# A change to a kernel

A Trainium2 kernel in raw Bass. Each change is traced through the code before it is run; then its result is given, and at the end why.

## The inputs

The reference program's inputs, by name, type and shape:

~~~text
L0_attn_x: float32 [2, 2048, 256]
L0_attn_Wq: float32 [256, 256]
L0_attn_Wk: float32 [256, 256]
L0_attn_Wv: float32 [256, 256]
L0_attn_Wg: float32 [256, 256]
L0_attn_Wo: float32 [256, 256]
L0_attn_Wb: float32 [256, 16]
L0_attn_Wa: float32 [256, 16]
L0_attn_dt_bias: float32 [16]
L0_attn_A_log: float32 [16]
L0_attn_norm_w: float32 [16]
L0_ffn_w_gate: int32 [768, 256]
L0_ffn_w_up: int32 [768, 256]
L0_ffn_w_down: int32 [256, 768]
L1_attn_Lambda_real: float32 [128]
L1_attn_Lambda_imag: float32 [128]
L1_attn_C_real: float32 [256, 128]
L1_attn_C_imag: float32 [256, 128]
L1_attn_param_D: float32 [256]
L1_attn_gamma: float32 [256]
L1_attn_beta: float32 [256]
L1_ffn_weights: float32 [256, 256]
L1_ffn_scale: float32 [256]
L1_ffn_bias: float32 [256]
~~~

## The kernel

This version passes the check below. Parts that the changes do not touch are left out, as marked.

~~~python
from contextlib import ExitStack
import concourse.bass as bass
from concourse import mybir
F32 = mybir.dt.float32
F32R = mybir.dt.float32r
I32 = mybir.dt.int32
ALU = mybir.AluOpType
ACT = mybir.ActivationFunctionType
AX_X = mybir.AxisListType.X
P = 128
DM = 256
KD = DM // P
HID = 768
MH = HID // P
NH, HD, CH = 16, 16, 64
G2 = NH * HD // P
BLK = 4
SLOT_LAG = 5
TWO_PI_A = 6.28125
TWO_PI_B = 6.283185307179586 - 6.28125
N_CONST = 6 * P + 8 + 2
ROUND = 12582912.0
class Engine:
    def __init__(self, name, sem):
        self.name, self.sem, self.count, self.queue, self.seen = name, sem, 0, [], {}
    def wait(self, *tokens):
        for sem, value in [t for t in tokens if t is not None]:
            if self.seen.get(id(sem), 0) < value:
                self.seen[id(sem)] = value
                self.queue.append(lambda eng, s=sem, v=value: eng.wait_ge(s, v))
    def put(self, issue, *tokens, signal=True):
        self.wait(*tokens)
        if not signal:
            self.queue.append(issue)
            return None
        self.count += 1
        self.queue.append(lambda eng, s=self.sem: issue(eng).then_inc(s, 1))
        return (self.sem, self.count)
    def replay(self, eng):
        for step in self.queue:
            step(eng)
def alternate(tasks):
    tasks = list(tasks)
    while tasks:
        for task in list(tasks):
            if next(task, "end") == "end":
                tasks.remove(task)
def build(nc, io, n_tiles, tiles_per_seq, stop_after=99):
    NT, TB = n_tiles, tiles_per_seq
    NBLK = NT // BLK
    ctx = ExitStack()
    with ctx:
        def sem(name):
            return ctx.enter_context(nc.semaphore(name))
        def sb(name, cols, dt=F32):
            return ctx.enter_context(nc.sbuf_tensor(name, [P, cols], dt))
        pe, act, dve, pool, sp = (Engine(n, sem(f"{n}_done")) for n in ("pe", "act", "dve", "pool", "sp"))
        bank = [ctx.enter_context(nc.psum_tensor(f"bank{i}", [P, 512], F32)) for i in range(8)]
        X_sb = sb("X", NT * DM)
        X = X_sb[:].rearrange("p (t d) -> p t d", t=NT)
        stats = sb("ln_stats", 6 * BLK)
        mean_var = sb("ln_mean_var", 2 * NT)
        MV = mean_var[:].rearrange("p (t two) -> p t two", two=2)
# ... lines 64 to 67 left out
        upto = consts[:, P:2 * P]
        after = consts[:, 2 * P:3 * P]
        before = consts[:, 3 * P:4 * P]
        head_diag = consts[:, 4 * P:5 * P]
        head_rows = consts[:, 5 * P:5 * P + 8]
# ... lines 73 to 92 left out
        def take(cols):
            taken[0] += 1
            return lent[0].enter_context(nc.sbuf_tensor(f"lent{taken[0]}", [P, cols], F32))[:]
        all_engines = (pe, act, dve, pool, sp)
        dma_tokens = []
        def load(name, dst, src, *tokens):
            s = sem(name)
            sp.wait(*tokens)
            sp.queue.append(lambda eng: eng.dma_start(dst, src).then_inc(s, 16))
            dma_tokens.append((s, 16))
            return (s, 16)
        def phase():
            now = [(e.sem, e.count) for e in (pe, act, dve, pool) if e.count] + list(dma_tokens)
            for e in all_engines:
                e.wait(*now)
            lent[0].close()
            lent[0] = ExitStack()
        def copy_act(dst, src, *tok):
            return act.put(lambda e: e.activation(dst, src, ACT.Copy), *tok)
        def copy(dst, src, *tok):
            return dve.put(lambda e: e.tensor_copy(dst, src), *tok)
        def tt(eng, dst, a, b, op, *tok):
            return eng.put(lambda e: e.tensor_tensor(dst, a, b, op), *tok)
        def ts(eng, dst, a, s1, s2, op0, op1, *tok):
            if op1 is None:
                return eng.put(lambda e: e.tensor_scalar(dst, a, s1, None, op0), *tok)
            return eng.put(lambda e: e.tensor_scalar(dst, a, s1, s2, op0, op1), *tok)
        def stt(dst, a, s, b, op0, op1, *tok):
            return dve.put(lambda e: e.scalar_tensor_tensor(out=dst, in0=a, scalar=s, in1=b, op0=op0, op1=op1), *tok)
        def activate(dst, src, func, *tok, scale=1.0):
            return act.put(lambda e: e.activation(dst, src, func, scale=scale), *tok)
        def mm(dst, lhsT, rhs, *tok, start=True, stop=True, signal=True):
            return pe.put(lambda e: e.matmul(dst, lhsT, rhs, start=start, stop=stop), *tok, signal=signal)
        def turn(dst, src, *tok, signal=True):
            return pe.put(lambda e: e.transpose(dst, src, ident), *tok, signal=signal)
        def bcast_last(ap, n):
            a = ap.shape[1]
            return ap.unsqueeze(2).to_broadcast([ap.shape[0], a, n])
        def bcast_mid(ap, n):
            return ap.unsqueeze(1).to_broadcast([ap.shape[0], n, ap.shape[1]])
        def inverse_sqrt(dst, src, times, eps, work, *tok):
            n = dst.shape[1]
            v, y, t = (work[:, k * n:(k + 1) * n] for k in range(3))
            d = ts(dve, v, src, times, eps, ALU.mult, ALU.add, *tok)
            a = activate(y, v, ACT.Ln, d)
            a = activate(y, y, ACT.Exp, a, scale=-0.5)
            d = tt(dve, t, y, y, ALU.mult, a)
            d = tt(dve, t, t, v, ALU.mult, d)
            d = ts(dve, t, t, -0.5, 1.5, ALU.mult, ALU.add, d)
            return tt(dve, dst, y, t, ALU.mult, d)
        stat_free = [None] * BLK
        def tile_stats(t, *tok):
            s = stats[:, 6 * (t % BLK):6 * (t % BLK) + 6]
            d = dve.put(lambda e: e.bn_stats(s, X[:, t, :]), *tok)
            return dve.put(lambda e: e.bn_aggr(MV[:, t, :], s), d)
        def norm_factors(*tok):
            norm_ready[0] = inverse_sqrt(rstd[:], MV[:, :, 1], 1.0, 1e-5, newton[:], *tok)
            return norm_ready[0]
        norm_ready = [None]
        def normalize(dst, t, *tok):
            return ts(dve, dst, X[:, t, :], MV[:, t, 0:1], rstd[:, t:t + 1], ALU.subtract, ALU.mult, norm_ready[0], *tok)
        def split(hi, lo, src, *tok):
            a = copy_act(hi.bitcast(F32R), src, *tok)
            return a, tt(dve, lo.bitcast(F32R), src, hi, ALU.subtract, a)
        const_in = load("consts_in", consts[:], io["consts"])
        x_in = []
        x_tiles = io["x"].rearrange("(t p) d -> p t d", p=P)
        for b in range(NBLK):
            x_in.append(load(f"x_in{b}", X[:, BLK * b:BLK * b + BLK, :], x_tiles[:, BLK * b:BLK * b + BLK, :]))
        def integer_weights(name, dst, src, rows):
            n = dst.shape[1]
            raw = take(n)
            got = load(name + "_in", raw.bitcast(I32).rearrange("p (k n) -> p k n", k=rows),
                       src.rearrange("(k p) n -> p k n", p=P))
            return pool.put(lambda e: e.tensor_copy(dst.bitcast(F32R), raw.bitcast(I32)), got)
# ... lines 168 to 200 left out
        while w < P:
            R, I = pow_re[:, 1:1 + w], pow_im[:, 1:1 + w]
# ... lines 203 to 244 left out
        taps_dram = nc.dram_tensor("taps_scratch", (DM, 2 * P), F32, kind="Internal")
# ... lines 246 to 249 left out
        def transposed_block(b, xn, xn_free, tbanks, tbank_free):
            for j in range(BLK):
                d = normalize(xn[:, j * DM:(j + 1) * DM], BLK * b + j, xn_free if j == 0 else None)
            for k in range(KD):
                for j in range(BLK):
                    p = turn(tbanks[k][:, j * P:(j + 1) * P], xn[:, j * DM + k * P:j * DM + (k + 1) * P],
                             d, tbank_free[k] if j == 0 else None, signal=(j == BLK - 1))
            return p
        def swiglu_ffn():
# ... lines 259 to 261 left out
            XT = [[[take(512) for _ in range(KD)] for _ in range(2)] for _ in range(2)]
            H = [[take(MH * 512) for _ in range(2)] for _ in range(2)]
            S = [take(512) for _ in range(3)]
# ... lines 265 to 271 left out
            def prepare(b):
                s = b % 2
                p = transposed_block(b, xn, free["xn"], tbank, free["t"])
                free["xn"] = p
                out = []
                for k in range(KD):
                    hi, lo = split(XT[s][0][k], XT[s][1][k], tbank[k][:], p, free["XT"][s])
                    free["t"][k] = lo
                ready[b] = lo
# ... lines 281 to 327 left out
        def binary_ffn(last=False):
            norm_factors(st_last[0])
            xn = take(BLK * DM)
            XT = [[[take(512) for _ in range(KD)] for _ in range(2)] for _ in range(2)]
            Y = [take(DM) for _ in range(3)]
# ... lines 333 to 336 left out
            def prepare(b):
                s = b % 2
                p = transposed_block(b, xn, free["xn"], tbank, free["t"])
                free["xn"] = p
                for k in range(KD):
                    hi, lo = split(XT[s][0][k], XT[s][1][k], tbank[k][:], p, free["XT"][s])
                    free["t"][k] = lo
                ready[b] = lo
# ... lines 345 to 373 left out
        def delta_attention():
            QKVG = 4 * DM
# ... lines 376 to 387 left out
            NG = NT * NH
# ... lines 389 to 392 left out
            XT = [take(512) for _ in range(KD)]
# ... lines 394 to 432 left out
            sfree = [None, None]
            for t in range(NT):
                for g in range(G2):
                    i = t * G2 + g
                    d = copy(spread[i % 2].rearrange("p (h d) -> p h d", h=8),
                             bcast_last(adec[:, t * NH + 8 * g:t * NH + 8 * g + 8], HD), d, sfree[i % 2])
                    p = mm(bank[2][:, 2 * i:2 * i + 2], spread[i % 2], chunk_rows, d)
                    sfree[i % 2] = p
            a = activate(egl, bank[2][:, 0:G2 * NT * 2], ACT.Exp, p)
            phase()
            lent[0] = mark
            def two(cols):
                return [take(cols) for _ in range(2)]
            sq = take(512)
            ssq, rs_qk, nw_work = take(32), two(32), take(96)
            Kn, Qn, Kb = two(DM), two(DM), take(DM)
            FT = two(3 * DM)
            PY0 = two(NH * 160)
            Kd = two(2 * DM)
            Qg, gate_f = two(DM), two(DM)
            gtmp = take(DM)
            UW = two(2 * DM)
            Oin, Qeff = two(DM), two(DM)
            DU, KX, QX = take(512), take(512), take(512)
            AT = two(512)
            Qm = [[take(512) for _ in range(2)] for _ in range(2)]
            PY = [[take(4 * 160) for _ in range(2)] for _ in range(2)]
            QT2 = take(G2 * 2 * P).rearrange("p (g c n) -> p g c n", g=G2, c=2)
            MT = take(512)
            St = [[take(P) for _ in range(2)] for _ in range(G2)]
            o_sb, o_sq, o_ss, o_rs, o_work = take(DM), take(DM), take(NH), take(NH), take(3 * NH)
            oT = take(DM)
            z0 = pool.put(lambda e: e.memset(QT2, 0.0))
            misc_free = [None, None]
            misc_n = [0]
            def misc():
                i = misc_n[0] % 2
                misc_n[0] += 1
                return 6 + i, misc_free[i]
            def release(i, tok):
                misc_free[i - 6] = tok
            tile_ready, group_ready = {}, {}
            tile_read = {}
            def hs(ap):
                return ap.rearrange("p (h d) -> p h d", d=HD)
            def prepare(t):
                s = t % 2
                old = tile_read.get(t - 2, ())
                gcol = slice(t * NH, (t + 1) * NH)
                d = normalize(xn_t, t, xn_free[0])
                bi, fr = misc()
                for k in range(KD):
                    p = turn(bank[bi][:, k * P:(k + 1) * P], xn_t[:, k * P:(k + 1) * P], d, fr, signal=(k == KD - 1))
                xn_free[0] = p
                xt_ready = copy_act(xT_t, bank[bi][:, 0:DM], p, xT_free[0])
                release(bi, xt_ready)
                yield
                bi, fr = misc()
                for k in range(KD):
                    p = mm(bank[bi][:], xT_t[:, k * P:(k + 1) * P], w_in[:, k, 0:512], fr, xt_ready,
                           start=(k == 0), stop=(k == 1), signal=(k == 1))
                qk = bank[bi][:].rearrange("p (n d) -> p n d", d=HD)
                a = activate(sq, bank[bi][:], ACT.Square, p, sq_free[0])
                d = dve.put(lambda e: e.tensor_reduce(ssq, sq.rearrange("p (n d) -> p n d", d=HD), AX_X, ALU.add), a)
                sq_free[0] = d
                yield
                bj, fr = misc()
                for k in range(KD):
                    p2 = mm(bank[bj][:], xT_t[:, k * P:(k + 1) * P], w_in[:, k, 512:1024], fr,
                            start=(k == 0), stop=(k == 1), signal=(k == 1))
                xT_free[0] = p2
                d = inverse_sqrt(rs_qk[s], ssq, 1.0, 1e-6, nw_work, d, *old)
                d = ts(dve, rs_qk[s][:, 0:NH], rs_qk[s][:, 0:NH], 0.25, None, ALU.mult, None, d)
                yield
                dq = tt(dve, hs(Qn[s]), qk[:, 0:NH, :], bcast_last(rs_qk[s][:, 0:NH], HD), ALU.mult, d, *old)
                dk = tt(dve, hs(Kn[s]), qk[:, NH:, :], bcast_last(rs_qk[s][:, NH:], HD), ALU.mult, d, *old)
                release(bi, dk)
                py = PY0[s].rearrange("p (h n) -> p h n", n=160)
                dv = tt(dve, py[:, :, P:P + HD], hs(bank[bj][:, 0:DM]), bcast_last(beta[:, gcol], HD), ALU.mult, p2, *old)
                yield
                g = tt(pool, hs(Kb), hs(Kn[s]), bcast_last(beta[:, gcol], HD), ALU.mult, dk, kb_free[0])
                g2 = tt(pool, py[:, :, P + HD:], hs(Kb), bcast_last(eg[:, gcol], HD), ALU.mult, g, *old)
                a = activate(gate_f[s], bank[bj][:, DM:], ACT.Exp, p2, dv, *old, scale=-1.0)
                d = ts(dve, gate_f[s], gate_f[s], 1.0, None, ALU.add, None, a)
                d = dve.put(lambda e: e.reciprocal(gate_f[s], gate_f[s]), d)
                d = tt(dve, gate_f[s], gate_f[s], bank[bj][:, DM:], ALU.mult, d)
                release(bj, d)
                gw = tt(pool, gate_f[s], gate_f[s], nw_row, ALU.mult, d)
                yield
                gq = tt(pool, hs(Qg[s]), hs(Qn[s]), bcast_last(eg[:, gcol], HD), ALU.mult, dq, *old)
                kd = tt(pool, hs(Kd[s][:, 0:DM]), hs(Kn[s]), bcast_last(ekd[:, gcol], HD), ALU.mult, dk, *old)
                kd = ts(pool, Kd[s][:, DM:], Kd[s][:, 0:DM], chunk_rows[:, 1:2], None, ALU.mult, None, kd)
                kd = ts(pool, Kd[s][:, 0:DM], Kd[s][:, 0:DM], chunk_rows[:, 0:1], None, ALU.mult, None, kd)
                yield
                bi, fr = misc()
                for i, src in enumerate((Kn[s], Kb)):
                    for k in range(G2):
                        p = turn(bank[bi][:, (2 * i + k) * P:(2 * i + k + 1) * P], src[:, k * P:(k + 1) * P], fr, dk, g,
                                 signal=(i == 1 and k == 1))
                kb_free[0] = p
                a = copy_act(FT[s][:, 0:512], bank[bi][:], p, *old)
                release(bi, a)
                yield
                bi, fr = misc()
                for k in range(G2):
                    p = turn(bank[bi][:, k * P:(k + 1) * P], Qn[s][:, k * P:(k + 1) * P], fr, dq, signal=(k == 1))
                a = copy_act(FT[s][:, 512:768], bank[bi][:, 0:DM], p, *old)
                release(bi, a)
                tile_ready[t] = (a, g2, gw, gq, kd, dv)
                yield
            sq_free, kb_free, xn_free, xT_free = [None], [None], [None], [None]
            xn_t, xT_t = take(DM), take(DM)
            shared = {"DU": None, "KX": None, "QX": None}
            slot_free = [[None] * 3, [None] * 3]
            at_free = [None, None]
            def solve(t, grp, slot):
                s, g = t % 2, grp // 2
                bq, b0, b1 = bank[3 * slot], bank[3 * slot + 1], bank[3 * slot + 2]
                f = slot_free[slot]
                ready = tile_ready[t]
                hcol = slice(t * NH + 4 * grp, t * NH + 4 * grp + 4)
                rows = head_rows[:, 4 * (grp % 2):4 * (grp % 2) + 4]
                v4 = lambda ap: ap.rearrange("p (h n) -> p h n", h=4)
                Em, Es = PY[slot][1][:, 0:512], Qm[slot][1]
                KT, KbT, QT = (FT[s][:, i * DM + g * P:i * DM + (g + 1) * P] for i in range(3))
                gd = tt(pool, v4(DU), bcast_mid(upto, 4), bcast_last(adec[:, hcol], P), ALU.mult, shared["DU"])
                gk = tt(pool, v4(KX), bcast_mid(KbT, 4), bcast_last(rows, P), ALU.mult, shared["KX"], *ready)
                dq = tt(dve, v4(QX), bcast_mid(QT, 4), bcast_last(rows, P), ALU.mult, shared["QX"], *ready)
                pd = mm(bq[:], after, DU, gd, f[0])
                shared["DU"] = pd
                a = activate(Em, bq[:], ACT.Exp, pd, f[1])
                pk = mm(b0[:], KT, KX, gk, f[1])
                pq = mm(b1[:], KT, QX, dq, f[2])
                shared["KX"], shared["QX"] = pk, pq
                ge = tt(pool, v4(Es), v4(Em), bcast_mid(before, 4), ALU.mult, a, f[1])
                gm = tt(pool, v4(Em), v4(Em), bcast_mid(upto, 4), ALU.mult, ge)
                yield
                Q = Qm[slot][0]
                d = tt(dve, Q, b0[:], Es, ALU.mult, pk, ge, at_free[slot])
                da = tt(dve, AT[slot], b1[:], Em, ALU.mult, pq, gm, at_free[slot])
                for h in range(4):
                    p = turn(bq[:, h * P:(h + 1) * P], Q[:, h * P:(h + 1) * P], d, a, signal=(h == 3))
                py = PY0[s][:, grp * 640:(grp + 1) * 640].rearrange("p (h n) -> p h n", n=160)
                dp = copy_act(py[:, :, 0:P], v4(bq[:]), p, *tile_read.get(t - 2, ()))
                dqr = d
                dy = da
                yield
                for lev in range(3):
                    Qn_, PYn = Qm[slot][(lev + 1) % 2], PY[slot][lev % 2].rearrange("p (h n) -> p h n", n=160)
                    for h in range(4):
                        bk = (b0, b1)[h // 2]
                        p1 = mm(bk[:, (h % 2) * 160:(h % 2) * 160 + 160], Q[:, h * P:(h + 1) * P], py[:, h, :],
                                dp, dqr, dy, signal=(h == 3))
                    for h in range(4):
                        p2 = mm(bq[:, h * P:(h + 1) * P], py[:, h, 0:P], Q[:, h * P:(h + 1) * P], signal=(h == 3))
                    for i, bk in enumerate((b0, b1)):
                        src = bk[:, 0:320].rearrange("p (h n) -> p h n", n=160)
                        dp = copy_act(PYn[:, 2 * i:2 * i + 2, 0:P], src[:, :, 0:P], p1)
                        dy = tt(dve, PYn[:, 2 * i:2 * i + 2, P:], src[:, :, P:], py[:, 2 * i:2 * i + 2, P:], ALU.add, p1, dp)
                    dqr = copy(Qn_, bq[:], p2)
                    Q, py = Qn_, PYn
                    yield
                last = PY[slot][1].rearrange("p (h n) -> p h n", n=160)
                for h in range(4):
                    p1 = mm(b0[:, h * 32:h * 32 + 32], Q[:, h * P:(h + 1) * P], py[:, h, P:], dy, dqr, signal=(h == 3))
                for h in range(4):
                    p2 = mm(bq[:, h * P:(h + 1) * P], py[:, h, 0:P], Q[:, h * P:(h + 1) * P], dp, signal=(h == 3))
                ps0 = b0[:, 0:P].rearrange("p (h n) -> p h n", n=32)
                dy = tt(dve, last[:, :, P:], ps0, py[:, :, P:], ALU.add, p1)
                Qn_ = Qm[slot][0]
                dqr = copy(Qn_, bq[:], p2)
                Q = Qn_
                yield
                for h in range(4):
                    p1 = mm(b1[:, h * 32:h * 32 + 32], Q[:, h * P:(h + 1) * P], last[:, h, P:], dy, dqr, signal=(h == 3))
                ps1 = b1[:, 0:P].rearrange("p (h n) -> p h n", n=32)
                Y5 = PY[slot][0].rearrange("p (h n) -> p h n", n=160)
                dy = tt(dve, Y5[:, :, P:], ps1, last[:, :, P:], ALU.add, p1)
                yield
                for h in range(4):
                    p1 = mm(b0[:, h * 32:h * 32 + 32], Q[:, h * P:(h + 1) * P], Y5[:, h, P:], dy, signal=(h == 3))
                dz = copy(last[:, :, P:], ps0, p1)
                yield
                for h in range(4):
                    p1 = mm(b1[:, h * 32:h * 32 + 32], Q[:, h * P:(h + 1) * P], last[:, h, P:], dz, signal=(h == 3))
                uw = UW[s].rearrange("p (w h d) -> p h w d", w=2, h=NH)[:, 4 * grp:4 * grp + 4]
                dy = tt(dve, uw, b1[:, 0:P].rearrange("p (h w d) -> p h w d", w=2, d=HD),
                        Y5[:, :, P:].rearrange("p h (w d) -> p h w d", w=2), ALU.add, p1, *tile_read.get(t - 2, ()))
                dy2 = tt(dve, Y5[:, :, 0:32], ps1, Y5[:, :, P:], ALU.add, p1)
                yield
                for h in range(4):
                    p1 = mm(b0[:, h * 32:h * 32 + 32], AT[slot][:, h * P:(h + 1) * P], Y5[:, h, 0:32], dy2, da, signal=(h == 3))
                at_free[slot] = p1
                hsl = slice(grp * 64, grp * 64 + 64)
                old = tile_read.get(t - 2, ())
                d1 = dve.put(lambda e: e.tensor_copy(hs(Oin[s][:, hsl]), ps0[:, :, 0:HD]), p1, *old)
                d2 = tt(dve, hs(Qeff[s][:, hsl]), hs(Qg[s][:, hsl]), ps0[:, :, HD:], ALU.subtract, p1, *old)
                f[0], f[1], f[2] = dqr, d2, dy2
                group_ready[(t, grp)] = d2
                yield
            s_tok = [None] * G2
            qt_free, mt_free, o_free, oT_free = [z0] * G2, [None], [None], [None]
            def scan(t):
                s = t % 2
                done = [group_ready[(t, g)] for g in range(4)]
                seq_start = t % TB == 0
                U, W = UW[s][:, 0:DM], UW[s][:, DM:]
                bi, fr = misc()
                for g in range(G2):
                    p = turn(bank[bi][:, g * P:(g + 1) * P], Qeff[s][:, g * P:(g + 1) * P], fr, *done, signal=(g == G2 - 1))
                for c in range(2):
                    v = bank[bi][:, 0:DM].rearrange("p (g n) -> p g n", g=G2)
                    a = copy_act(QT2[:, :, c, c * CH:(c + 1) * CH], v[:, :, c * CH:(c + 1) * CH], p, *qt_free)
                release(bi, a)
                yield
                bi, fr = misc()
                kd2 = Kd[s].rearrange("p (c n) -> p c n", c=2)
                for g in range(G2):
                    p = mm(bank[bi][:, g * DM:(g + 1) * DM], W[:, g * P:(g + 1) * P], kd2[:, :, g * P:(g + 1) * P],
                           fr, *done, *tile_ready[t], signal=(g == G2 - 1))
                d = tt(dve, MT.rearrange("p (n m) -> p n m", n=4), bank[bi][:].rearrange("p (n m) -> p n m", n=4),
                       bcast_mid(head_diag, 4), ALU.mult, p, mt_free[0])
                release(bi, d)
                for i in range(4):
                    c = (t * G2 + i // 2) * 2 + i % 2
                    dm = stt(MT[:, i * P:(i + 1) * P], ident, egl[:, c:c + 1], MT[:, i * P:(i + 1) * P],
                             ALU.mult, ALU.subtract, d)
                yield
                if seq_start:
                    for g in range(G2):
                        s_tok[g] = dve.put(lambda e, g=g: e.memset(St[g][0], 0.0), s_free[g])
                bo, fro = misc()
                bu, fru = misc()
                for c in range(2):
                    for g in range(G2):
                        cur, nxt = St[g][c], St[g][1 - c]
                        u = bank[bu][:, (2 * g + c) * P:(2 * g + c + 1) * P]
                        mm(u, Kd[s][:, c * DM + g * P:c * DM + (g + 1) * P], U[:, g * P:(g + 1) * P], fru,
                           *([u_tok[0]] if u_tok[0] else []), stop=False, signal=False)
                        p = mm(u, MT[:, (2 * g + c) * P:(2 * g + c + 1) * P], cur, dm, s_tok[g], start=False)
                        s_new = tt(dve, nxt if c == 0 else S_end[g], u, head_diag, ALU.mult, p, s_free[g], s_end_free[g])
                        s_hold[(g, c)] = (s_tok[g], cur)
                        s_tok[g] = s_new
                        u_tok[0] = s_new
                    yield
                for g in range(G2):
                    o = bank[bo][:, g * P:(g + 1) * P]
                    mm(o, QT2[:, g, 0, :], St[g][0], fro, a, s_hold[(g, 0)][0], stop=False, signal=False)
                    p = mm(o, QT2[:, g, 1, :], St[g][1], s_hold[(g, 1)][0], start=False)
                    qt_free[g] = p
                    s_free[g] = p
                u_tok[0] = None
                release(bu, s_tok[G2 - 1])
                mt_free[0] = p
                for g in range(G2):
                    s_tok[g] = pool.put(lambda e, g=g: e.tensor_copy(St[g][0], S_end[g]), s_tok[g], p)
                    s_end_free[g] = s_tok[g]
                yield
                d = tt(dve, o_sb, bank[bo][:, 0:DM], Oin[s], ALU.add, p, o_free[0])
                release(bo, d)
                g_ = tt(pool, o_sq, o_sb, o_sb, ALU.mult, d)
                dr = dve.put(lambda e: e.tensor_reduce(o_ss, hs(o_sq), AX_X, ALU.add), g_)
                dr = inverse_sqrt(o_rs, o_ss, 1.0 / HD, 1e-5, o_work, dr)
                yield
                d = tt(dve, hs(o_sb), hs(o_sb), bcast_last(o_rs, HD), ALU.mult, dr)
                g_ = tt(pool, o_sb, o_sb, gate_f[s], ALU.mult, d)
                tile_read[t] = (g_, p, d)
                bi, fr = misc()
                for g in range(G2):
                    p = turn(bank[bi][:, g * P:(g + 1) * P], o_sb[:, g * P:(g + 1) * P], fr, g_, signal=(g == G2 - 1))
                o_free[0] = p
                a = copy_act(oT, bank[bi][:, 0:DM], p, oT_free[0])
                release(bi, a)
                yield
                bi, fr = misc()
                for k in range(KD):
                    p = mm(bank[bi][:, 0:DM], oT[:, k * P:(k + 1) * P], w_out[:, k, :], a, fr,
                           start=(k == 0), stop=(k == KD - 1), signal=(k == KD - 1))
                oT_free[0] = p
                d = tt(dve, X[:, t, :], bank[bi][:, 0:DM], X[:, t, :], ALU.add, p)
                release(bi, d)
                st_last[0] = tile_stats(t, d)
                yield
            S_end = [take(P) for _ in range(G2)]
            s_free, s_end_free, s_hold, u_tok = [None] * G2, [None] * G2, {}, [None]
            def solves(slot):
                for _ in range(SLOT_LAG * slot):
                    yield
                for t in range(NT):
                    while t not in tile_ready:
                        yield
                    for grp in (slot, slot + 2):
                        yield from solve(t, grp, slot)
            def around():
                yield from prepare(0)
                yield from prepare(1)
                for t in range(NT):
                    while any((t, g) not in group_ready for g in range(4)):
                        yield
                    yield from scan(t)
                    if t + 2 < NT:
                        yield from prepare(t + 2)
            alternate([solves(0), solves(1), around()])
            phase()
        def state_space():
            n0 = norm_factors(st_last[0])
            U = take(NT * DM).rearrange("p (t d) -> p t d", t=NT)
            CPG = 16
            T = [take(CPG * P) for _ in range(4)]
            S = [[take(2 * DM) for _ in range(2)] for _ in range(NT // TB)]
            Z = [take(2 * DM) for _ in range(2)]
            W = [take(2 * DM) for _ in range(2)]
# ... lines 745 to 748 left out
            def load_toeplitz(i):
                r = i % 4
                sp.wait(t_free[r])
                src = bass.AP(tensor=taps_dram, offset=i * CPG * 2 * P + 1, ap=[[1, P], [2 * P, CPG], [1, P]])
                sp.queue.append(lambda eng: eng.dma_start(T[r].rearrange("p (h l) -> p h l", h=CPG), src).then_inc(t_sem[r], 16))
                return (t_sem[r], 16 * (i // 4 + 1))
# ... lines 755 to 843 left out
def constants():
    import numpy as np
    i = np.arange(P)
    same = (i[:, None] // CH) == (i[None, :] // CH)
    parts = [np.eye(P), (i[:, None] <= i[None, :]) & same, (i[:, None] > i[None, :]) & same,
             (i[:, None] < i[None, :]) & same, (i[:, None] // HD) == (i[None, :] // HD),
             (i[:, None] // HD) == np.arange(8)[None, :], (i[:, None] // CH) == np.arange(2)[None, :],
             np.eye(P)[::-1]]
    return np.concatenate([np.asarray(p, np.float32) for p in parts], axis=1)
_RENAMED = {"w_gate": "L0_ffn_w_gate", "w_up": "L0_ffn_w_up", "w_down": "L0_ffn_w_down", "w_bin": "L1_ffn_weights",
# ... lines 854 to 858 left out
_TRANSPOSED = ("w_gate", "w_up", "w_down", "w_bin", "C_re", "C_im")
def kernel(_stop=99, _launch=None, **inputs):
# ... lines 861 to 865 left out
    B, L, D = x.shape
# ... lines 867 to 872 left out
    io = {n: nc.dram_tensor(f"in_{n}", a.shape, mybir.dt.from_np(a.dtype), kind="ExternalInput").ap()
          for n, a in arrays.items()}
    io["out"] = nc.dram_tensor("out", (B * L, D), F32, kind="ExternalOutput").ap()
# ... lines 876 to 882 left out
~~~

## The check

Each version is built for the chip and then run in the instruction-level simulator with its race detector on. The run must end, and the outputs must be finite and agree with the reference within bounds. A version can fail by a data race, a semaphore race, a deadlock, NaN or inf, wrong values, a read of memory that it has not written, or a refusal by the build. The simulator fills memory that was never written with NaN and refuses most reads of bytes that still belong to an earlier tile. The race detector takes semaphore waits and drains, with what follows from them, as order. Queue order serves between TensorE's matmuls and transposes, except in the row-tile case below; on another engine it does not order a compute instruction's write after an earlier compute instruction's read, whatever the distance. It also counts as data races, when nothing orders them, two engines on one PSUM bank and 32-partition quadrant, reads included; two matmuls from different row tiles of one tiling mode into one bank and quadrant; and two Pool instructions in which different Q7 cores both read or both write the same 16 partitions, the cores being counted from each operand's start partition. A wait on an engine's compute instruction covers its earlier compute instructions. Most reads of SBUF or PSUM bytes last written under another tensor's name are refused, padding included.

## Change 1, to the kernel above

~~~diff
--- before.py
+++ after.py
@@ -19,6 +19,7 @@
 TWO_PI_A = 6.28125
 TWO_PI_B = 6.283185307179586 - 6.28125
 N_CONST = 6 * P + 8 + 2
+RSQRT_GUESS = 1597463007.0
 ROUND = 12582912.0
 class Engine:
     def __init__(self, name, sem):
@@ -134,13 +135,13 @@
             n = dst.shape[1]
             v, y, t = (work[:, k * n:(k + 1) * n] for k in range(3))
             d = ts(dve, v, src, times, eps, ALU.mult, ALU.add, *tok)
-            a = activate(y, v, ACT.Ln, d)
-            a = activate(y, y, ACT.Exp, a, scale=-0.5)
-            d = tt(dve, t, y, y, ALU.mult, a)
-            d = tt(dve, t, t, v, ALU.mult, d)
-            d = ts(dve, t, t, -0.5, 1.5, ALU.mult, ALU.add, d)
-            return tt(dve, dst, y, t, ALU.mult, d)
-        stat_free = [None] * BLK
+            d = ts(dve, t.bitcast(I32), v.bitcast(I32), 1, None, ALU.logical_shift_right, None, d)
+            d = ts(dve, y.bitcast(I32), t.bitcast(I32), -1.0, RSQRT_GUESS, ALU.mult, ALU.add, d)
+            for step in range(3):
+                d = tt(dve, t, y, y, ALU.mult, d)
+                d = stt(t, t, -0.5, v, ALU.mult, ALU.mult, d)
+                d = stt(dst if step == 2 else y, t, 1.5, y, ALU.add, ALU.mult, d)
+            return d
         def tile_stats(t, *tok):
             s = stats[:, 6 * (t % BLK):6 * (t % BLK) + 6]
             d = dve.put(lambda e: e.bn_stats(s, X[:, t, :]), *tok)
@@ -450,11 +451,11 @@
             PY0 = two(NH * 160)
             Kd = two(2 * DM)
             Qg, gate_f = two(DM), two(DM)
-            gtmp = take(DM)
             UW = two(2 * DM)
             Oin, Qeff = two(DM), two(DM)
-            DU, KX, QX = take(512), take(512), take(512)
-            AT = two(512)
+            DU, KX, QX, Em, Es = (take(512) for _ in range(5))
+            Q0 = two(512)
+            AT = [two(512), two(512)]
             Qm = [[take(512) for _ in range(2)] for _ in range(2)]
             PY = [[take(4 * 160) for _ in range(2)] for _ in range(2)]
             QT2 = take(G2 * 2 * P).rearrange("p (g c n) -> p g c n", g=G2, c=2)
@@ -464,12 +465,17 @@
             oT = take(DM)
             z0 = pool.put(lambda e: e.memset(QT2, 0.0))
             misc_free = [None, None]
-            misc_n = [0]
+            misc_n, misc_held = [0], set()
             def misc():
-                i = misc_n[0] % 2
-                misc_n[0] += 1
-                return 6 + i, misc_free[i]
+                while True:
+                    for i in (misc_n[0] % 2, (misc_n[0] + 1) % 2):
+                        if i not in misc_held:
+                            misc_n[0] = i + 1
+                            misc_held.add(i)
+                            return 6 + i, misc_free[i]
+                    yield
             def release(i, tok):
+                misc_held.discard(i - 6)
                 misc_free[i - 6] = tok
             tile_ready, group_ready = {}, {}
             tile_read = {}
@@ -480,14 +486,14 @@
                 old = tile_read.get(t - 2, ())
                 gcol = slice(t * NH, (t + 1) * NH)
                 d = normalize(xn_t, t, xn_free[0])
-                bi, fr = misc()
+                bi, fr = yield from misc()
                 for k in range(KD):
                     p = turn(bank[bi][:, k * P:(k + 1) * P], xn_t[:, k * P:(k + 1) * P], d, fr, signal=(k == KD - 1))
                 xn_free[0] = p
                 xt_ready = copy_act(xT_t, bank[bi][:, 0:DM], p, xT_free[0])
                 release(bi, xt_ready)
                 yield
-                bi, fr = misc()
+                bi, fr = yield from misc()
                 for k in range(KD):
                     p = mm(bank[bi][:], xT_t[:, k * P:(k + 1) * P], w_in[:, k, 0:512], fr, xt_ready,
                            start=(k == 0), stop=(k == 1), signal=(k == 1))
@@ -496,17 +502,17 @@
                 d = dve.put(lambda e: e.tensor_reduce(ssq, sq.rearrange("p (n d) -> p n d", d=HD), AX_X, ALU.add), a)
                 sq_free[0] = d
                 yield
-                bj, fr = misc()
+                d = inverse_sqrt(rs_qk[s], ssq, 1.0, 1e-6, nw_work, d, *old)
+                d = ts(dve, rs_qk[s][:, 0:NH], rs_qk[s][:, 0:NH], 0.25, None, ALU.mult, None, d)
+                yield
+                dq = tt(dve, hs(Qn[s]), qk[:, 0:NH, :], bcast_last(rs_qk[s][:, 0:NH], HD), ALU.mult, d, *old)
+                dk = tt(dve, hs(Kn[s]), qk[:, NH:, :], bcast_last(rs_qk[s][:, NH:], HD), ALU.mult, d, *old)
+                release(bi, dk)
+                bj, fr = yield from misc()
                 for k in range(KD):
                     p2 = mm(bank[bj][:], xT_t[:, k * P:(k + 1) * P], w_in[:, k, 512:1024], fr,
                             start=(k == 0), stop=(k == 1), signal=(k == 1))
                 xT_free[0] = p2
-                d = inverse_sqrt(rs_qk[s], ssq, 1.0, 1e-6, nw_work, d, *old)
-                d = ts(dve, rs_qk[s][:, 0:NH], rs_qk[s][:, 0:NH], 0.25, None, ALU.mult, None, d)
-                yield
-                dq = tt(dve, hs(Qn[s]), qk[:, 0:NH, :], bcast_last(rs_qk[s][:, 0:NH], HD), ALU.mult, d, *old)
-                dk = tt(dve, hs(Kn[s]), qk[:, NH:, :], bcast_last(rs_qk[s][:, NH:], HD), ALU.mult, d, *old)
-                release(bi, dk)
                 py = PY0[s].rearrange("p (h n) -> p h n", n=160)
                 dv = tt(dve, py[:, :, P:P + HD], hs(bank[bj][:, 0:DM]), bcast_last(beta[:, gcol], HD), ALU.mult, p2, *old)
                 yield
@@ -524,7 +530,7 @@
                 kd = ts(pool, Kd[s][:, DM:], Kd[s][:, 0:DM], chunk_rows[:, 1:2], None, ALU.mult, None, kd)
                 kd = ts(pool, Kd[s][:, 0:DM], Kd[s][:, 0:DM], chunk_rows[:, 0:1], None, ALU.mult, None, kd)
                 yield
-                bi, fr = misc()
+                bi, fr = yield from misc()
                 for i, src in enumerate((Kn[s], Kb)):
                     for k in range(G2):
                         p = turn(bank[bi][:, (2 * i + k) * P:(2 * i + k + 1) * P], src[:, k * P:(k + 1) * P], fr, dk, g,
@@ -533,7 +539,7 @@
                 a = copy_act(FT[s][:, 0:512], bank[bi][:], p, *old)
                 release(bi, a)
                 yield
-                bi, fr = misc()
+                bi, fr = yield from misc()
                 for k in range(G2):
                     p = turn(bank[bi][:, k * P:(k + 1) * P], Qn[s][:, k * P:(k + 1) * P], fr, dq, signal=(k == 1))
                 a = copy_act(FT[s][:, 512:768], bank[bi][:, 0:DM], p, *old)
@@ -542,41 +548,66 @@
                 yield
             sq_free, kb_free, xn_free, xT_free = [None], [None], [None], [None]
             xn_t, xT_t = take(DM), take(DM)
-            shared = {"DU": None, "KX": None, "QX": None}
-            slot_free = [[None] * 3, [None] * 3]
-            at_free = [None, None]
+            slot_free = [None, None]
+            work_free = {"DU": None, "KX": None, "QX": None, "E": None}
+            front_ready, q0_read = {}, {}
+            at_free = {}
+            v4 = lambda ap: ap.rearrange("p (h n) -> p h n", h=4)
+            def form(t, grp):
+                s, g, slot = t % 2, grp // 2, grp % 2
+                ready, old = tile_ready[t], tile_read.get(t - 2, ())
+                turn_no = 2 * t + grp // 2
+                hcol = slice(t * NH + 4 * grp, t * NH + 4 * grp + 4)
+                rows = head_rows[:, 4 * (grp % 2):4 * (grp % 2) + 4]
+                KT, KbT, QT = (FT[s][:, i * DM + g * P:i * DM + (g + 1) * P] for i in range(3))
+                at = AT[slot][turn_no % 2]
+                gd = tt(pool, v4(DU), bcast_mid(upto, 4), bcast_last(adec[:, hcol], P), ALU.mult, work_free["DU"])
+                gk = tt(pool, v4(KX), bcast_mid(KbT, 4), bcast_last(rows, P), ALU.mult, work_free["KX"], *ready)
+                dq = tt(dve, v4(QX), bcast_mid(QT, 4), bcast_last(rows, P), ALU.mult, work_free["QX"], *ready)
+                yield
+                bi, fr = yield from misc()
+                pd = mm(bank[bi][:], after, DU, gd, fr)
+                work_free["DU"] = pd
+                a = activate(Em, bank[bi][:], ACT.Exp, pd, work_free["E"])
+                release(bi, a)
+                ge = tt(pool, v4(Es), v4(Em), bcast_mid(before, 4), ALU.mult, a, work_free["E"])
+                gm = tt(pool, v4(Em), v4(Em), bcast_mid(upto, 4), ALU.mult, ge)
+                yield
+                while turn_no > 0 and (slot, turn_no - 1) not in q0_read:
+                    yield
+                bi, fr = yield from misc()
+                pk = mm(bank[bi][:], KT, KX, gk, fr)
+                work_free["KX"] = pk
+                d = tt(dve, Q0[slot], bank[bi][:], Es, ALU.mult, pk, ge, q0_read.get((slot, turn_no - 1)))
+                release(bi, d)
+                bj, fr = yield from misc()
+                pq = mm(bank[bj][:], KT, QX, dq, fr)
+                work_free["QX"] = pq
+                da = tt(dve, at, bank[bj][:], Em, ALU.mult, pq, gm, at_free.get((slot, turn_no - 2)))
+                release(bj, da)
+                work_free["E"] = da
+                yield
+                bi, fr = yield from misc()
+                for h in range(4):
+                    p = turn(bank[bi][:, h * P:(h + 1) * P], Q0[slot][:, h * P:(h + 1) * P], d, fr, signal=(h == 3))
+                py = PY0[s][:, grp * 640:(grp + 1) * 640].rearrange("p (h n) -> p h n", n=160)
+                dp = copy_act(py[:, :, 0:P], v4(bank[bi][:]), p, *old)
+                release(bi, dp)
+                front_ready[(t, grp)] = (d, da, dp, ready[-1], ready[1])
+                yield
             def solve(t, grp, slot):
                 s, g = t % 2, grp // 2
+                turn_no = 2 * t + grp // 2
                 bq, b0, b1 = bank[3 * slot], bank[3 * slot + 1], bank[3 * slot + 2]
-                f = slot_free[slot]
-                ready = tile_ready[t]
-                hcol = slice(t * NH + 4 * grp, t * NH + 4 * grp + 4)
-                rows = head_rows[:, 4 * (grp % 2):4 * (grp % 2) + 4]
-                v4 = lambda ap: ap.rearrange("p (h n) -> p h n", h=4)
-                Em, Es = PY[slot][1][:, 0:512], Qm[slot][1]
-                KT, KbT, QT = (FT[s][:, i * DM + g * P:i * DM + (g + 1) * P] for i in range(3))
-                gd = tt(pool, v4(DU), bcast_mid(upto, 4), bcast_last(adec[:, hcol], P), ALU.mult, shared["DU"])
-                gk = tt(pool, v4(KX), bcast_mid(KbT, 4), bcast_last(rows, P), ALU.mult, shared["KX"], *ready)
-                dq = tt(dve, v4(QX), bcast_mid(QT, 4), bcast_last(rows, P), ALU.mult, shared["QX"], *ready)
-                pd = mm(bq[:], after, DU, gd, f[0])
-                shared["DU"] = pd
-                a = activate(Em, bq[:], ACT.Exp, pd, f[1])
-                pk = mm(b0[:], KT, KX, gk, f[1])
-                pq = mm(b1[:], KT, QX, dq, f[2])
-                shared["KX"], shared["QX"] = pk, pq
-                ge = tt(pool, v4(Es), v4(Em), bcast_mid(before, 4), ALU.mult, a, f[1])
-                gm = tt(pool, v4(Em), v4(Em), bcast_mid(upto, 4), ALU.mult, ge)
-                yield
-                Q = Qm[slot][0]
-                d = tt(dve, Q, b0[:], Es, ALU.mult, pk, ge, at_free[slot])
-                da = tt(dve, AT[slot], b1[:], Em, ALU.mult, pq, gm, at_free[slot])
-                for h in range(4):
-                    p = turn(bq[:, h * P:(h + 1) * P], Q[:, h * P:(h + 1) * P], d, a, signal=(h == 3))
+                while (t, grp) not in front_ready:
+                    yield
+                dqr, da, dp, *rhs_ready = front_ready[(t, grp)]
+                pe.wait(slot_free[slot], *rhs_ready)
+                dve.wait(*rhs_ready)
+                dy = da
+                at = AT[slot][turn_no % 2]
+                Q = Q0[slot]
                 py = PY0[s][:, grp * 640:(grp + 1) * 640].rearrange("p (h n) -> p h n", n=160)
-                dp = copy_act(py[:, :, 0:P], v4(bq[:]), p, *tile_read.get(t - 2, ()))
-                dqr = d
-                dy = da
-                yield
                 for lev in range(3):
                     Qn_, PYn = Qm[slot][(lev + 1) % 2], PY[slot][lev % 2].rearrange("p (h n) -> p h n", n=160)
                     for h in range(4):
@@ -590,6 +621,8 @@
                         dp = copy_act(PYn[:, 2 * i:2 * i + 2, 0:P], src[:, :, 0:P], p1)
                         dy = tt(dve, PYn[:, 2 * i:2 * i + 2, P:], src[:, :, P:], py[:, 2 * i:2 * i + 2, P:], ALU.add, p1, dp)
                     dqr = copy(Qn_, bq[:], p2)
+                    if lev == 0:
+                        q0_read[(slot, turn_no)] = p2
                     Q, py = Qn_, PYn
                     yield
                 last = PY[slot][1].rearrange("p (h n) -> p h n", n=160)
@@ -621,13 +654,13 @@
                 dy2 = tt(dve, Y5[:, :, 0:32], ps1, Y5[:, :, P:], ALU.add, p1)
                 yield
                 for h in range(4):
-                    p1 = mm(b0[:, h * 32:h * 32 + 32], AT[slot][:, h * P:(h + 1) * P], Y5[:, h, 0:32], dy2, da, signal=(h == 3))
-                at_free[slot] = p1
+                    p1 = mm(b0[:, h * 32:h * 32 + 32], at[:, h * P:(h + 1) * P], Y5[:, h, 0:32], dy2, da, signal=(h == 3))
+                at_free[(slot, turn_no)] = p1
                 hsl = slice(grp * 64, grp * 64 + 64)
                 old = tile_read.get(t - 2, ())
                 d1 = dve.put(lambda e: e.tensor_copy(hs(Oin[s][:, hsl]), ps0[:, :, 0:HD]), p1, *old)
                 d2 = tt(dve, hs(Qeff[s][:, hsl]), hs(Qg[s][:, hsl]), ps0[:, :, HD:], ALU.subtract, p1, *old)
-                f[0], f[1], f[2] = dqr, d2, dy2
+                slot_free[slot] = d2
                 group_ready[(t, grp)] = d2
                 yield
             s_tok = [None] * G2
@@ -637,7 +670,7 @@
                 done = [group_ready[(t, g)] for g in range(4)]
                 seq_start = t % TB == 0
                 U, W = UW[s][:, 0:DM], UW[s][:, DM:]
-                bi, fr = misc()
+                bi, fr = yield from misc()
                 for g in range(G2):
                     p = turn(bank[bi][:, g * P:(g + 1) * P], Qeff[s][:, g * P:(g + 1) * P], fr, *done, signal=(g == G2 - 1))
                 for c in range(2):
@@ -645,7 +678,7 @@
                     a = copy_act(QT2[:, :, c, c * CH:(c + 1) * CH], v[:, :, c * CH:(c + 1) * CH], p, *qt_free)
                 release(bi, a)
                 yield
-                bi, fr = misc()
+                bi, fr = yield from misc()
                 kd2 = Kd[s].rearrange("p (c n) -> p c n", c=2)
                 for g in range(G2):
                     p = mm(bank[bi][:, g * DM:(g + 1) * DM], W[:, g * P:(g + 1) * P], kd2[:, :, g * P:(g + 1) * P],
@@ -661,8 +694,7 @@
                 if seq_start:
                     for g in range(G2):
                         s_tok[g] = dve.put(lambda e, g=g: e.memset(St[g][0], 0.0), s_free[g])
-                bo, fro = misc()
-                bu, fru = misc()
+                bu, fru = yield from misc()
                 for c in range(2):
                     for g in range(G2):
                         cur, nxt = St[g][c], St[g][1 - c]
@@ -675,14 +707,15 @@
                         s_tok[g] = s_new
                         u_tok[0] = s_new
                     yield
+                u_tok[0] = None
+                release(bu, s_tok[G2 - 1])
+                bo, fro = yield from misc()
                 for g in range(G2):
                     o = bank[bo][:, g * P:(g + 1) * P]
                     mm(o, QT2[:, g, 0, :], St[g][0], fro, a, s_hold[(g, 0)][0], stop=False, signal=False)
                     p = mm(o, QT2[:, g, 1, :], St[g][1], s_hold[(g, 1)][0], start=False)
                     qt_free[g] = p
                     s_free[g] = p
-                u_tok[0] = None
-                release(bu, s_tok[G2 - 1])
                 mt_free[0] = p
                 for g in range(G2):
                     s_tok[g] = pool.put(lambda e, g=g: e.tensor_copy(St[g][0], S_end[g]), s_tok[g], p)
@@ -697,14 +730,14 @@
                 d = tt(dve, hs(o_sb), hs(o_sb), bcast_last(o_rs, HD), ALU.mult, dr)
                 g_ = tt(pool, o_sb, o_sb, gate_f[s], ALU.mult, d)
                 tile_read[t] = (g_, p, d)
-                bi, fr = misc()
+                bi, fr = yield from misc()
                 for g in range(G2):
                     p = turn(bank[bi][:, g * P:(g + 1) * P], o_sb[:, g * P:(g + 1) * P], fr, g_, signal=(g == G2 - 1))
                 o_free[0] = p
                 a = copy_act(oT, bank[bi][:, 0:DM], p, oT_free[0])
                 release(bi, a)
                 yield
-                bi, fr = misc()
+                bi, fr = yield from misc()
                 for k in range(KD):
                     p = mm(bank[bi][:, 0:DM], oT[:, k * P:(k + 1) * P], w_out[:, k, :], a, fr,
                            start=(k == 0), stop=(k == KD - 1), signal=(k == KD - 1))
@@ -719,8 +752,6 @@
                 for _ in range(SLOT_LAG * slot):
                     yield
                 for t in range(NT):
-                    while t not in tile_ready:
-                        yield
                     for grp in (slot, slot + 2):
                         yield from solve(t, grp, slot)
             def around():
@@ -732,7 +763,13 @@
                     yield from scan(t)
                     if t + 2 < NT:
                         yield from prepare(t + 2)
-            alternate([solves(0), solves(1), around()])
+            def forms():
+                for t in range(NT):
+                    while t not in tile_ready:
+                        yield
+                    for grp in range(4):
+                        yield from form(t, grp)
+            alternate([solves(0), forms(), solves(1), around()])
             phase()
         def state_space():
             n0 = norm_factors(st_last[0])
~~~

### Trace

1. The diff in order:
   - `RSQRT_GUESS` is added. `inverse_sqrt` loses Ln/Exp and gains a shift, an int32 multiply-add and three Newton steps on dve, over `work` thirds v, y, t. `stat_free` goes.
   - `gtmp` goes. `Em`, `Es` and `Q0` get buffers, and `AT` becomes four.
   - `misc()` becomes a generator with `misc_held` over banks 6 and 7.
   - `prepare` takes `bj` after `release(bi, dk)`.
   - The front of `solve` becomes `form`, on misc banks, with `work_free`, `front_ready` and `q0_read`. `slot_free` is one token per slot.
   - `scan` takes `bo` after releasing `bu`. A task `forms()` joins `alternate`.

2. `inverse_sqrt` values. y0 = guess - (bits(v) >> 1). The shift is bitwise on int32 in and out. The second op computes in fp32 and writes int32. The Trainium skill says DVE integers are exact only below 2^24, so y0's bits are off by about a hundred units in a mantissa of 2^23, which is trivial for a seed. A step gives t = y*y, then (t*-0.5)*v, then (t+1.5)*y, so y(1.5 - 0.5vy²). From a 3.5% seed error, three steps go to about 2e-3, 5e-6, and then rounding. v is at least eps, so it is positive. Every op waits on the previous `d`. The last writes `dst`.

3. Is `work` rewritten while an older call still reads it? In `prepare` the first write of v waits the new `tensor_reduce` token, a later dve count than the whole older call. In `scan` it waits `dr`, and in `norm_factors` it waits `st_last`. Those close it. Did act's waits inside the old function order anything else? The act writers left in the interleaved tasks carry their own tokens: `xT_free`, `sq_free`, `dv` plus `old`, `old`, `work_free["E"]`, `qt_free`, `oT_free`, `p1`. `ssq` is rewritten after Square, which follows PE and `normalize`, a later dve count than the old `ssq` read.

4. Space. Growth is 1024 (Em, Es) + 1024 (Q0) + 1024 (AT) - 256 = 2816 columns, 11264 bytes. The printed takes in this scope, new ones included, sum to about 26128 columns, 104512 bytes. Left-out takes and NT keep the total from being formed, though roughly 100 KiB remain for X, weights and factors.

5. `misc()`. Can all tasks stall holding banks? `prepare` holds the qk bank over two yields, releases it, then takes `bj`. `scan` holds `bu`, releases it, then takes `bo`. `form` releases before each acquisition. At most one bank per task, with two tasks using misc and two banks, always leaves one. `yield from misc()` returns the pair, and every acquisition is matched by a release.

6. Does any released bank have a reader outside its token? The qk bank is read by Square and then dq and dk, with dk behind the act through `d`. `bj` is read by dv, by Exp (waits dv), then by the last dve op, whose token releases it. In `form` the releases are a, d, da and dp, each the sole reader. `bu` is released with the last dve read. If `bo` is the same bank, its first matmul waits `fro`, that token. The matmul with `start=True` for `bo` is issued after the u groups close, so no open group loses its bits.

7. Build-loop progress. Forms go (0,0), (0,1), (0,2), (0,3) with slot 0,1,0,1 and turn_no 0,0,1,1. Form (0,2) waits for `(0, 0)` in `q0_read`, set in solve(0,0) at lev 0, which needs only `front_ready[(0,0)]`, already set. For tile 5, grp 3 the turn is 11 and needs (1,10), from solve(5,1), already formed. prepare(t+2) needs scan(t), which needs the four groups of t, formed without tile t+2. For the last tile the forms just end. Every token names an already queued instruction, so the queues have no cycle.

8. `Q0`: written by `d` waiting `q0_read` of the previous turn, which is the p2 of lev 0. Other readers are form's transposes and the p1 matmuls, all earlier on PE. After lev 0, Q moves to Qm[1], then Qm[0], Qm[1], Qm[0]. `Q0` has no later reader.

9. `AT`: turn n uses index n % 2 and waits `at_free.get((slot, n-2))`. Could the get yield None for n ≥ 2? Form n passes the loop only once solve n-1 has done lev 0, and solve n-2 of that slot finished before it. The key exists.

10. `Em`/`Es`: act writes Em after `work_free["E"]` = previous da. da waited gm, itself after ge, and the Es read by d is an earlier dve instruction. ge waits a and E. DU, KX and QX wait pd, pk and pq. One `forms` task serves both slots, so the shared tokens are current.

11. PSUM banks 0–5. `slot_free[slot]` = d2 replaces three tokens. dqr, dy and dy2 are earlier dve ops. Act's reads of b0 and b1 precede dy, which waits dp. The first lev matmul follows `pe.wait(slot_free...)`. PY and Qm writes wait p1 or p2 behind it, so old Y5 reads and the dy2 write are ordered too. PY[slot][1] is fully written in cols 0:P at lev 1 and in P: by dy, so dropping Em from it leaves nothing unwritten.

12. Right-hand sides. `tile_ready` is (a, g2, gw, gq, kd, dv), so `ready[-1]` is dv and `ready[1]` is g2, the two writers of PY0 columns 128:160. PE and dve wait both. The Qg read in d2 needs gq: form's dq waited `*ready` earlier in the dve queue. PE matmul pk reads FT after gk, which waited `*ready`.

13. Does form running ahead hit live data? Form(t) writes PY0[t%2] after `old` = tile_read[t-2]: p covers the PE reads of t-2, d the dve ones. FT, overwritten by prepare(t+2), was read by gk, dq, pk and pq of form(t), all issued before scan(t)'s tokens.

14. Kb: g(1) overwrites Kb that g2(0) read on Pool, and `kb_free` covers only g. Pool program order gives nothing in this detector. After tile_ready[0], the next round runs forms before around, so form's dq waits g2(0) on dve before anything of prepare(1) is queued. g(1) waits the later dk(1), so it is ordered. Later tiles have g_ from `old`.

15. Moved `bj` matmuls: xT_t is protected because `xt_ready` was waited on PE earlier and `xT_free[0] = p2` is still set before the next act write. The two operands in each new op start at partition 0 and are legal SBUF or PSUM inputs. The Pool ops touch SBUF only.

16. Weighing. No step left a fault open. The riskiest new access is `d` writing `Q0[slot]` while the solve of the previous turn may still read it, closed by `q0_read.get((slot, turn_no - 1))` with the loop before it. Next is the Kb reuse, closed by form's dq. Unprinted lines (the sizes in `delta_attention`) remain the residue, with the int32 immediates. The forecast is a pass.

Verdict before the run: it passes the check (chance of passing: 85 in 100).

### Result

The version passed the check.

## Why change 1 passed

A near version failed with a data race:

~~~text
PsumBankConflict: PSUM bank conflict (core 0): Activation READ(bank7) and the earlier PE WRITE(bank7) both use PSUM bank 7, partitions 0-31, and nothing orders them: the earlier instruction is PE instruction #1051 and engine Activation is only synchronized with PE instructions through #1049.
Prior Instruction I-1351 :  PE Matmult out=[dt.float32@bank7_set:[[512, 128], [1, 512]]] in=[dt.float32@lent72_set:[[512, 128], [1, 512]], dt.float32@lent54_set:[[768, 128], [1, 128]]] start_tensor_calc=True stop_tensor_calc=True tile_size=(128, 128) tile_position=(0, 0)  update:S[pe_done]++1
[cut]
~~~

From that version to this one (the hunks that bear on the fault; 9 others are left out):

~~~diff
--- before.py
+++ after.py
@@ -466,10 +466,15 @@
             z0 = pool.put(lambda e: e.memset(QT2, 0.0))
             misc_free = [None, None]
-            misc_n = [0]
+            misc_n, misc_held = [0], set()
             def misc():
-                i = misc_n[0] % 2
-                misc_n[0] += 1
-                return 6 + i, misc_free[i]
+                while True:
+                    for i in (misc_n[0] % 2, (misc_n[0] + 1) % 2):
+                        if i not in misc_held:
+                            misc_n[0] = i + 1
+                            misc_held.add(i)
+                            return 6 + i, misc_free[i]
+                    yield
             def release(i, tok):
+                misc_held.discard(i - 6)
                 misc_free[i - 6] = tok
             tile_ready, group_ready = {}, {}
@@ -489,5 +494,5 @@
                 release(bi, xt_ready)
                 yield
-                bi, fr = misc()
+                bi, fr = yield from misc()
                 for k in range(KD):
                     p = mm(bank[bi][:], xT_t[:, k * P:(k + 1) * P], w_in[:, k, 0:512], fr, xt_ready,
@@ -498,15 +503,15 @@
                 sq_free[0] = d
                 yield
-                bj, fr = misc()
+                d = inverse_sqrt(rs_qk[s], ssq, 1.0, 1e-6, nw_work, d, *old)
+                d = ts(dve, rs_qk[s][:, 0:NH], rs_qk[s][:, 0:NH], 0.25, None, ALU.mult, None, d)
+                yield
+                dq = tt(dve, hs(Qn[s]), qk[:, 0:NH, :], bcast_last(rs_qk[s][:, 0:NH], HD), ALU.mult, d, *old)
+                dk = tt(dve, hs(Kn[s]), qk[:, NH:, :], bcast_last(rs_qk[s][:, NH:], HD), ALU.mult, d, *old)
+                release(bi, dk)
+                bj, fr = yield from misc()
                 for k in range(KD):
                     p2 = mm(bank[bj][:], xT_t[:, k * P:(k + 1) * P], w_in[:, k, 512:1024], fr,
                             start=(k == 0), stop=(k == 1), signal=(k == 1))
                 xT_free[0] = p2
-                d = inverse_sqrt(rs_qk[s], ssq, 1.0, 1e-6, nw_work, d, *old)
-                d = ts(dve, rs_qk[s][:, 0:NH], rs_qk[s][:, 0:NH], 0.25, None, ALU.mult, None, d)
-                yield
-                dq = tt(dve, hs(Qn[s]), qk[:, 0:NH, :], bcast_last(rs_qk[s][:, 0:NH], HD), ALU.mult, d, *old)
-                dk = tt(dve, hs(Kn[s]), qk[:, NH:, :], bcast_last(rs_qk[s][:, NH:], HD), ALU.mult, d, *old)
-                release(bi, dk)
                 py = PY0[s].rearrange("p (h n) -> p h n", n=160)
                 dv = tt(dve, py[:, :, P:P + HD], hs(bank[bj][:, 0:DM]), bcast_last(beta[:, gcol], HD), ALU.mult, p2, *old)
@@ -569,12 +574,12 @@
                 gm = tt(pool, v4(Em), v4(Em), bcast_mid(upto, 4), ALU.mult, ge)
                 yield
-                bi, fr = misc()
+                while turn_no > 0 and (slot, turn_no - 1) not in q0_read:
+                    yield
+                bi, fr = yield from misc()
                 pk = mm(bank[bi][:], KT, KX, gk, fr)
                 work_free["KX"] = pk
-                while turn_no > 0 and (slot, turn_no - 1) not in q0_read:
-                    yield
                 d = tt(dve, Q0[slot], bank[bi][:], Es, ALU.mult, pk, ge, q0_read.get((slot, turn_no - 1)))
                 release(bi, d)
-                bj, fr = misc()
+                bj, fr = yield from misc()
                 pq = mm(bank[bj][:], KT, QX, dq, fr)
                 work_free["QX"] = pq
@@ -690,6 +695,5 @@
                     for g in range(G2):
                         s_tok[g] = dve.put(lambda e, g=g: e.memset(St[g][0], 0.0), s_free[g])
-                bo, fro = misc()
-                bu, fru = misc()
+                bu, fru = yield from misc()
                 for c in range(2):
                     for g in range(G2):
@@ -704,4 +708,7 @@
                         u_tok[0] = s_new
                     yield
+                u_tok[0] = None
+                release(bu, s_tok[G2 - 1])
+                bo, fro = yield from misc()
                 for g in range(G2):
                     o = bank[bo][:, g * P:(g + 1) * P]
@@ -710,6 +717,4 @@
                     qt_free[g] = p
                     s_free[g] = p
-                u_tok[0] = None
-                release(bu, s_tok[G2 - 1])
                 mt_free[0] = p
                 for g in range(G2):
~~~

The easiest place to break was banks 6 and 7, now shared by two tasks. Before the change only `around()` called `misc()`, one step after another, so alternation with `misc_free` was enough. Now `forms()` calls it too, while `prepare` keeps the qk bank over two yields. `misc_free[i]` holds the last released token, so it says nothing of a holder that has not yet called `release`. `if i not in misc_held` refuses such a bank, and `misc_held.discard(i - 6)` frees it only as the final reader's token is stored.

The near version handed out `6 + i` blindly. Its message names a PE write to bank 7 of 512 columns, with operands lent54 (768 columns) and lent72 (512). Counting the `take` calls, lent72 lies 18 after lent54, which makes them `FT[0]` and `QX`: the `pq` matmul of `form`. Activation knew PE only through #1049, while `pq` was #1051, so its read belongs to another, unreleased use of the bank, likely `prepare`'s Square or its gate Exp; the message does not name it.

The passing version also avoids holding a bank while seeking a second (`bj` after `release(bi, dk)`, `bo` after `release(bu, ...)`) or while waiting for a solve (the `q0_read` loop now comes before `misc()`), so exclusion cannot stall the build. The deciding rule, one engine per PSUM bank and quadrant unless ordered, is in the message and the Trainium skill.

On a chip. No chip run of this version is shown, and a pass in the simulator leaves that open.

The trace in hindsight. The forecast was right. Steps 5 and 6 carry it: one bank per task at most, two tasks, two banks, and each release token behind every reader. Neither says outright that `misc_held` keeps a second task off an unreleased bank, which is what the near run shows, and step 16 ranks `Q0` and Kb as the risks instead. The recount agrees: 26128 columns, 104512 bytes, growth 11264 bytes; turn 11 for tile 5, group 3. Step 4 rests partly on left-out lines. The result settles for the checker the open doubts over space and over the int32 shift and multiply-add.

To carry over. When a second interleaved build-time task starts sharing a rotating set of PSUM banks, check that a bank cannot be handed out before its holder has recorded the last reader's token, and that no task holds one bank while seeking another.
